# Expert second layer: regrouping the last two hidden blocks by token block, with a per-block handoff to the bias, weighting and scatter-add steps

A Trainium2 kernel in raw Bass, reviewed for correctness before it was run.

## The reference

~~~python
import numpy as np
import jax
import jax.numpy as jnp
def _softmax(x, axis=-1):
    return jax.nn.softmax(x, axis=axis)
def _gelu(x):
    return jax.nn.gelu(x, approximate=True)
def _silu(x):
    return jax.nn.silu(x)
def _sigmoid(x):
    return jax.nn.sigmoid(x)
def _layernorm(x, axis=-1, eps=1e-05):
    m = jnp.mean(x, axis=axis, keepdims=True)
    v = jnp.var(x, axis=axis, keepdims=True)
    return (x - m) / jnp.sqrt(v + eps)
def _scatter_add(tgt, idx, src, axis=0):
    return tgt.at[idx].add(src)
def _segment_sum(src, seg, n):
    return jax.ops.segment_sum(src, seg, n)
kernel_name = 'mk_seq_preln_d1_jaxref_r4_629980'
def setup_inputs(seed: int=0):
    np.random.seed(seed)
    _w = jnp.asarray
    def _L0_attn_setup():
        import jax, jax.numpy as jnp
        import numpy as np
        HID = 512
        HEADS = 16
        HD = HID // HEADS
        EPS = 1e-06
        def _heads(x, b, s):
            return x.reshape(b, s, HEADS, HD).transpose(0, 2, 1, 3)
        key = jax.random.key(seed)
        ks = jax.random.split(key, 9)
        s = 1.0 / np.sqrt(HID)
        return {'hidden_states': jax.random.normal(ks[0], (4, 1024, HID), jnp.float32), 'q_w': jax.random.normal(ks[1], (HID, HID), jnp.float32) * s, 'q_b': jnp.zeros((HID,), jnp.float32), 'k_w': jax.random.normal(ks[2], (HID, HID), jnp.float32) * s, 'k_b': jnp.zeros((HID,), jnp.float32), 'v_w': jax.random.normal(ks[3], (HID, HID), jnp.float32) * s, 'v_b': jnp.zeros((HID,), jnp.float32), 'o_w': jax.random.normal(ks[4], (HID, HID), jnp.float32) * s, 'o_b': jnp.zeros((HID,), jnp.float32)}
    _L0_attn_in = _L0_attn_setup()
    def _L0_ffn_setup():
        import math
        import jax, jax.numpy as jnp
        import numpy as np
        NUM_EXPERTS = 8
        TOP_K = 2
        CAP_FACTOR = 1.25
        D_MODEL = 512
        D_HIDDEN = 2048
        B, S = (4, 512)
        key = jax.random.key(seed)
        ks = jax.random.split(key, 6)
        x = jax.random.normal(ks[0], (B, S, D_MODEL), dtype=jnp.float32)
        gating_w = jax.random.normal(ks[1], (D_MODEL, NUM_EXPERTS), dtype=jnp.float32) * (1.0 / math.sqrt(D_MODEL))
        w1 = jax.random.normal(ks[2], (NUM_EXPERTS, D_MODEL, D_HIDDEN), dtype=jnp.float32) * (1.0 / math.sqrt(D_MODEL))
        b1 = jnp.zeros((NUM_EXPERTS, D_HIDDEN), dtype=jnp.float32)
        w2 = jax.random.normal(ks[3], (NUM_EXPERTS, D_HIDDEN, D_MODEL), dtype=jnp.float32) * (1.0 / math.sqrt(D_HIDDEN))
        b2 = jnp.zeros((NUM_EXPERTS, D_MODEL), dtype=jnp.float32)
        return {'x': x, 'gating_w': gating_w, 'w1': w1, 'b1': b1, 'w2': w2, 'b2': b2}
    _L0_ffn_in = _L0_ffn_setup()
    _d = {'L0_attn_hidden_states': _L0_attn_in['hidden_states'], 'L0_attn_q_w': _L0_attn_in['q_w'], 'L0_attn_q_b': _L0_attn_in['q_b'], 'L0_attn_k_w': _L0_attn_in['k_w'], 'L0_attn_k_b': _L0_attn_in['k_b'], 'L0_attn_v_w': _L0_attn_in['v_w'], 'L0_attn_v_b': _L0_attn_in['v_b'], 'L0_attn_o_w': _L0_attn_in['o_w'], 'L0_attn_o_b': _L0_attn_in['o_b'], 'L0_ffn_gating_w': _L0_ffn_in['gating_w'], 'L0_ffn_w1': _L0_ffn_in['w1'], 'L0_ffn_b1': _L0_ffn_in['b1'], 'L0_ffn_w2': _L0_ffn_in['w2'], 'L0_ffn_b2': _L0_ffn_in['b2']}
    _x0 = _d['L0_attn_hidden_states']
    _d['L0_attn_hidden_states'] = jax.random.normal(jax.random.fold_in(jax.random.key(seed), 1), (4, 1024, 512), dtype=_x0.dtype)
    del _x0
    return _d
def reference(L0_attn_hidden_states, L0_attn_q_w, L0_attn_q_b, L0_attn_k_w, L0_attn_k_b, L0_attn_v_w, L0_attn_v_b, L0_attn_o_w, L0_attn_o_b, L0_ffn_gating_w, L0_ffn_w1, L0_ffn_b1, L0_ffn_w2, L0_ffn_b2):
    def _L0_attn_ref(hidden_states, q_w, q_b, k_w, k_b, v_w, v_b, o_w, o_b):
        import jax, jax.numpy as jnp
        import numpy as np
        HID = 512
        HEADS = 16
        HD = HID // HEADS
        EPS = 1e-06
        def _heads(x, b, s):
            return x.reshape(b, s, HEADS, HD).transpose(0, 2, 1, 3)
        b, s, _ = hidden_states.shape
        q = _heads(hidden_states @ q_w.T + q_b, b, s)
        k = _heads(hidden_states @ k_w.T + k_b, b, s)
        v = _heads(hidden_states @ v_w.T + v_b, b, s)
        qp = jax.nn.elu(q) + 1.0
        kp = jax.nn.elu(k) + 1.0
        kv = jnp.einsum('bhsd,bhse->bhde', kp, v)
        z = jnp.einsum('bhsd,bhd->bhs', qp, kp.sum(axis=2))[..., None]
        attn = jnp.einsum('bhsd,bhde->bhse', qp, kv) / (z + EPS)
        out = attn.transpose(0, 2, 1, 3).reshape(b, s, HID)
        return out @ o_w.T + o_b
    def _L0_ffn_ref(x, gating_w, w1, b1, w2, b2):
        import math
        import jax, jax.numpy as jnp
        import numpy as np
        NUM_EXPERTS = 8
        TOP_K = 2
        CAP_FACTOR = 1.25
        D_MODEL = 512
        D_HIDDEN = 2048
        B, S = (4, 512)
        b, s, d = x.shape
        x_flat = x.reshape(-1, d)
        T = x_flat.shape[0]
        num_items = T * TOP_K
        capacity = int(math.ceil(num_items / NUM_EXPERTS * CAP_FACTOR))
        gates = jax.nn.softmax(x_flat @ gating_w, axis=-1)
        topk_w, topk_idx = jax.lax.top_k(gates, TOP_K)
        norm_w = topk_w / (jnp.sum(topk_w, axis=-1, keepdims=True) + 1e-08)
        flat_e = topk_idx.reshape(-1)
        flat_t = jnp.repeat(jnp.arange(T, dtype=jnp.int32), TOP_K)
        flat_w = norm_w.reshape(-1)
        onehot = (flat_e[:, None] == jnp.arange(NUM_EXPERTS)[None, :]).astype(jnp.int32)
        pos_all = jnp.cumsum(onehot, axis=0) - 1
        position = jnp.take_along_axis(pos_all, flat_e[:, None].astype(jnp.int32), axis=1)[:, 0]
        valid = position < capacity
        pos_scatter = jnp.where(valid, position, capacity)
        buf = jnp.zeros((NUM_EXPERTS, capacity, d), dtype=x.dtype)
        buf = buf.at[flat_e, pos_scatter].set(x_flat[flat_t], mode='drop')
        h = jnp.maximum(jnp.einsum('ecd,edh->ech', buf, w1) + b1[:, None, :], 0.0)
        out_e = jnp.einsum('ech,ehd->ecd', h, w2) + b2[:, None, :]
        pos_gather = jnp.minimum(position, capacity - 1)
        gathered = out_e[flat_e, pos_gather]
        w_eff = jnp.where(valid, flat_w, 0.0)
        out_flat = jnp.zeros_like(x_flat).at[flat_t].add(gathered * w_eff[:, None])
        return out_flat.reshape(b, s, d)
    x = L0_attn_hidden_states
    x = x + _L0_attn_ref(_layernorm(x, axis=-1), L0_attn_q_w, L0_attn_q_b, L0_attn_k_w, L0_attn_k_b, L0_attn_v_w, L0_attn_v_b, L0_attn_o_w, L0_attn_o_b)
    x = x + _L0_ffn_ref(_layernorm(x, axis=-1), L0_ffn_gating_w, L0_ffn_w1, L0_ffn_b1, L0_ffn_w2, L0_ffn_b2)
    return x
_drawn_inputs = setup_inputs
def setup_inputs(seed=0):
    import zlib
    import numpy as np
    out = dict(_drawn_inputs(seed))
    spreads = {'L0_attn_q_b': (0.0, 0.685),
     'L0_attn_k_b': (0.0, 0.8),
     'L0_attn_v_b': (0.0, 0.1),
     'L0_attn_o_b': (0.0, 0.1),
     'L0_ffn_b1': (0.0, 0.1),
     'L0_ffn_b2': (0.0, 0.1)}
    factors = {'L0_attn_q_w': 3.376}
    for name, (base, spread) in spreads.items():
        noise = np.random.default_rng([zlib.crc32(name.encode()), seed]).standard_normal(out[name].shape)
        drawn = base * np.exp(spread * noise) if base else spread * noise
        out[name] = jnp.asarray(drawn.astype(out[name].dtype))
    for name, factor in factors.items():
        out[name] = (out[name] * factor).astype(out[name].dtype)
    return out
~~~

## The kernel before

This version passed the check below.

Parts that the change does not touch are left out, as marked.

~~~python
from contextlib import ExitStack
import concourse.bass as bass
from concourse import mybir
F32 = mybir.dt.float32
F32R = mybir.dt.float32r
I32 = mybir.dt.int32
ALU = mybir.AluOpType
ACT = mybir.ActivationFunctionType
AX = mybir.AxisListType
P = 128
HEAD_DIM = 32
LN_EPS = 1e-5
Z_EPS = 1e-6
W_EPS = 1e-8
CAPACITY_NUM, CAPACITY_DEN = 5, 4
TOP_K = 2
PAD = 1024
PAD_SLOTS = 512
def moe_block(nc, x_in, wq_t, bq, wk_t, bk, wv_t, bv, wo_t, bo, gate_w, w1, b1, w2, b2, out):
    B, S, D = x_in.shape
    E, _, HID = w1.shape
    T = B * S
    NT = S // P
    KC = D // P
    G = KC
    HPG = P // HEAD_DIM
    CAP = T * TOP_K * CAPACITY_NUM // (E * CAPACITY_DEN)
    STRIDE = CAP + P
    SLOTS = E * STRIDE
    BT = 4
    TT = BT * P
    MC = HID // P
    PAIRS = MC // 2
    HB = S // 512
    R = NT * E
    ROUTE_STEPS = 36 + NT
    TPE = 3
    XRING = 4
    RRING = 3
    QSLOTS = 3
# ... lines 41 to 43 left out
    normed = nc.dram_tensor("normed", [T + PAD, D], F32).ap()
    normed_t = normed[0:T, :].rearrange("(b t p) d -> b t p d", b=B, p=P)
    table = nc.dram_tensor("slot_table", [SLOTS + PAD_SLOTS, 2], F32).ap()
    ctx = ExitStack()
    with ctx:
        def sb(name, shape, dt=F32, scope=ctx):
            return scope.enter_context(nc.sbuf_tensor(name, shape, dt))
        def sem(name):
            return ctx.enter_context(nc.semaphore(name))
        bank = [ctx.enter_context(nc.psum_tensor(f"bank{i}", [P, 512], F32)) for i in range(8)]
# ... lines 54 to 57 left out
        FOURS, EXTRA, BEFORE, PACKED, COUNT = range(5)
# ... lines 59 to 174 left out
        NTILES = B * NT
        W = P + HPG
        Z0 = 3 * R
        QC = HB * KC
        N_ATT = B * QC
        MATRICES = "vkqo"
        MATRIX_STEPS = (2, 2, 5, 8)
        STATS, NORM, TURN_X, VK, KV, QUERY = 0, 1, 2, 3, 4, 6
        RESIDUAL, NUM, TURN_A, OUT, TURN_N, LOGIT = 13, 13, 14, 15, 16, 16
        KVD = NT + KV
        ROUTE = NT + LOGIT
        STEPS = NTILES + LOGIT
        LAST_KEYS = NTILES + VK - OUT
        COUNTS, SCATTER = 3, 5
        EARLY_BATCHES = 2
        EARLY_TABLE = (EARLY_BATCHES - 1) * NT + ROUTE + SCATTER + 4
        EARLY_TURN = {EARLY_TABLE + 3: (0, 1), EARLY_TABLE + 4: (2, 3)}
        EARLY_W1 = {EARLY_TABLE - 1: 0, EARLY_TABLE + 5: 1}
        EARLY_W1_AT = {2 * j - 4: j for j in range(2, PAIRS)}
        EARLY_W2_AT = {2 * j - 1: j for j in range(1, PAIRS)}
        def tile_at(t, lag):
            v = t - lag
            return v if 0 <= v < NTILES else None
        def batch_at(t, lag):
            b, rest = divmod(t - lag, NT)
            return b if rest == 0 and 0 <= b < B else None
        def logit_bank(b):
            return bank[5] if b < B - 1 else bank[3]
        def out_bank(v):
            return bank[7] if v < LAST_KEYS else bank[2] if v < NTILES - NT else bank[4]
        def q_slot(half):
            return (half + 1) % QSLOTS
        carrier = n_("carrier")
        planned, plan_ready = n_("planned"), n_("plan_ready")
        def carry(eng):
            eng.sem_inc(carrier, 1)
        def tiles_of(eng, e):
            n = eng.value_load(plan[0:1, slice(e, e + 1) if isinstance(e, int) else bass.ds(e, 1)],
                               min_val=0, max_val=64 * (TPE * E + 1) + 63)
            return (n >> 4) & 3, (n >> 2) & 3, n & 3, n >> 6
        def matrix_half(m, half):
            return stage[:, m % 2, 1024 * half:1024 * (half + 1)].rearrange("p (c d) -> p c d", c=KC // 2)
        def alloc_b():
            names = {}
# ... lines 219 to 227 left out
            b("et_lo", [P, KC, TT], F32R)
            b("xg", [P, BT, D])
            b("h32", [P, 2, TT])
            b("h_hi", [P, 4, TT], F32R)
            b("h_lo", [P, 4, TT], F32R)
            raw("w2_raw", [P, MC, D])
            b("w2_lo", [P, MC, D], F32R)
            b("w2_hi", [P, MC, D], F32R)
            b("ys", [P, BT, D])
            return names
        pa.close()
        nb = alloc_b()
        w1_hi, w1_lo, w2_hi, w2_lo = (nb[k] for k in ("w1_hi", "w1_lo", "w2_hi", "w2_lo"))
        w1_raw, w2_raw = nb["w1_raw"], nb["w2_raw"]
        xg, et_hi, et_lo, h32, h_hi, h_lo = (nb[k] for k in ("xg", "et_hi", "et_lo", "h32", "h_hi", "h_lo"))
        ys = nb["ys"]
        w1_landed = [n_(f"w1_landed{j}") for j in range(PAIRS)]
        w2_landed = [n_(f"w2_landed{j}") for j in range(PAIRS)]
        w1_split_hi, w1_ready = n_("w1_split_hi"), n_("w1_ready")
        w2_split_hi, w2_ready = n_("w2_split_hi"), n_("w2_ready")
        b1_landed, b1_copied = n_("b1_landed"), n_("b1_copied")
        b2_landed = n_("b2_landed")
        tabg_landed, tabs_copied = n_("tabg_landed"), n_("tabs_copied")
        gathered = [n_(f"gathered{i}") for i in range(BT)]
        added = [n_(f"added{i}") for i in range(BT)]
        adds_done = n_("adds_done")
        et_full, et_split_hi, et_ready = n_("et_full"), n_("et_split_hi"), n_("et_ready")
        h_full, h32_done, h_split_hi, h_ready = n_("h_full"), n_("h32_done"), n_("h_split_hi"), n_("h_ready")
        mm2_done = n_("mm2_done")
        y_read, y_done = n_("y_read"), n_("y_done")
        ctx.enter_context(pb)
        h_bank = bank[1:3]
        et_bank = bank[3:5]
        y_bank = [bank[i] for i in (0, 5, 6, 7)]
        LAG = 2
        TURN = 11
        EARLY_NEXT = 13
        W1_AT = {2 * j + 4: j for j in range(6)}
        W2_AT = {2 * j + 7: j for j in range(5)}
        block = ctx.enter_context(nc.Block())
        @block.sync
        def _(sp):
            def load_x(v):
                if v >= XRING:
                    sp.wait_ge(xn_done, v - XRING + 1)
                sp.dma_start(xb[:, v % XRING, :], xrows[v // NT, v % NT]).then_inc(x_landed[v % XRING], 16)
            def load_residual(v):
                if v >= RRING:
                    sp.wait_ge(x1_done, v - RRING + 1)
                sp.dma_start(xr[:, v % RRING, :], xrows[v // NT, v % NT]).then_inc(r_landed[v % RRING], 16)
            def load_matrix(m, w):
                if m >= 2:
                    sp.wait_ge(st_lo, 2 * (m - 1))
# ... lines 281 to 309 left out
            def load_w1(e, j):
                w1v = w1[e] if isinstance(e, int) else w1[bass.ds(e, 1)].rearrange("a d h -> (a d) h")
                sp.dma_start(w1_raw[:, :, 256 * j:256 * (j + 1)],
                             w1v[:, 256 * j:256 * (j + 1)].rearrange("(c p) h -> p c h", p=P)) \
                    .then_inc(w1_landed[j], 16)
            def load_w2(e, j):
                w2v = w2[e] if isinstance(e, int) else w2[bass.ds(e, 1)].rearrange("a h d -> (a h) d")
                sp.dma_start(w2_raw[:, 2 * j:2 * j + 2, :],
                             w2v[256 * j:256 * (j + 1), :].rearrange("(c p) d -> p c d", p=P)) \
                    .then_inc(w2_landed[j], 16)
            def load_b2(e):
                b2v = b2[e:e + 1, :] if isinstance(e, int) else b2[bass.ds(e, 1), :]
                sp.dma_start(b2_cur[:], b2v.rearrange("a d -> (a d)").partition_broadcast(P)).then_inc(b2_landed, 16)
            for t in range(1, STEPS):
# ... lines 324 to 333 left out
                if t == NTILES + KV:
                    sp.wait_ge(k_full, NTILES)
                    for j in range(PAIRS):
                        load_w1(0, j)
                    load_b2(0)
# ... lines 339 to 347 left out
            sp.wait_ge(o_full, NTILES)
            for j in range(5, PAIRS):
                load_w2(0, j)
            sp.wait_ge(plan_ready, 1)
            with sp.Fori(0, E - 1) as e:
                _, _, extra, before = tiles_of(sp, e)
                g = before + extra
                for s in range(1, MC + LAG, 2):
                    if s < MC:
                        sp.wait_ge(h_full, MC * g + s + 1)
                        carry(sp)
                        load_w1(e + 1, s // 2)
                    if s > LAG:
                        sp.wait_ge(mm2_done, MC * g + s - LAG + 1 + 4)
                        carry(sp)
                        load_w2(e + 1, s // 2 - 1)
                sp.wait_ge(y_read, BT * (g + 1) + 1)
                carry(sp)
                load_b2(e + 1)
        @block.gpsimd
        def _(pool):
# ... lines 369 to 396 left out
            def load_table(e, t):
                at_ = (slice(e, e + 1) if isinstance(e, int) else bass.ds(e, 1),
                       slice(t, t + 1) if isinstance(t, int) else bass.ds(t, 1))
                first = pool.value_load(rows[0:1, at_[0], at_[1], 0], min_val=0, max_val=SLOTS + PAD_SLOTS - 3 * P)
                last = pool.value_load(rows[0:1, at_[0], at_[1], 1], min_val=0, max_val=SLOTS + PAD_SLOTS - P)
                carry(pool)
                nc.gpsimd.dma_start(tab_g[:, 0:3, :], table[bass.ds(first, 3 * P), :].rearrange("(h p) c -> p h c", p=P)) \
                    .then_inc(tabg_landed, 16)
                nc.gpsimd.dma_start(tab_g[:, 3, :], table[bass.ds(last, P), :]).then_inc(tabg_landed, 16)
            def gather(g):
                pool.wait_ge(tabg_landed, 32 * (g + 1))
                pool.wait_ge(et_full, KC * g + 1)
                carry(pool)
                for h in range(BT):
                    nc.gpsimd.indirect_dma_start(
                        out=xg[:, h, :], out_offset=None, in_=normed,
                        in_offset=bass.IndirectOffsetOnAxis(ap=tab_g[:, h, 0:1].bitcast(I32), axis=0),
                    ).then_inc(gathered[h], 16)
            def keep_table(g):
                for h in range(BT):
                    pool.wait_ge(gathered[h], 16 * (g + 1))
                carry(pool)
                nc.gpsimd.tensor_copy(tab_s[:], tab_g[:]).then_inc(tabs_copied, 1)
                pool.wait_ge(tabs_copied, g + 1)
            def add_rows(g):
                pool.wait_ge(y_done, BT * (g + 1))
                carry(pool)
                for h in range(BT):
                    nc.gpsimd.indirect_dma_start(
                        out=out, out_offset=bass.IndirectOffsetOnAxis(ap=tab_s[:, h, 0:1].bitcast(I32), axis=0),
                        in_=ys[:, h, :], in_offset=None, compute_op=ALU.add,
                    ).then_inc(added[h], 16)
                for h in range(BT):
                    pool.wait_ge(added[h], 16 * (g + 1))
                pool.sem_inc(adds_done, 1)
            pool.sem_inc(adds_done, 1)
            def scatter(b, c, first):
                pool.wait_ge(rec_done, TOP_K * b + c + 1)
                for i in range(first, first + NT // 2):
                    nc.gpsimd.indirect_dma_start(
                        out=table, out_offset=bass.IndirectOffsetOnAxis(ap=slot_i[:, c, i:i + 1], axis=0),
                        in_=rec[:, c, i, :], in_offset=None, bounds_check=SLOTS - 1, oob_is_err=False,
                    ).then_inc(scattered[(NT * c + i) % 4], 16)
            def scatter_landed(b):
                for q in range(4):
                    pool.wait_ge(scattered[q], 16 * (TOP_K * NT // 4) * (b + 1))
                pool.sem_inc(recs_free, 1)
            for t in range(STEPS):
                v = tile_at(t, RESIDUAL)
                if v is not None:
                    if v == 0:
                        pool.wait_ge(small_landed, 80)
                    pool.wait_ge(r_landed[v % RRING], 16 * (v // RRING + 1))
# ... lines 450 to 469 left out
                if t == EARLY_TABLE + 1:
# ... lines 471 to 475 left out
                    pool.wait_ge(tabg_landed, 32)
                    for h in range(BT):
                        nc.gpsimd.indirect_dma_start(
                            out=xg[:, h, :], out_offset=None, in_=normed[0:EARLY_BATCHES * S, :],
# ... lines 480 to 486 left out
            for c in range(TOP_K):
                for first in (0, NT // 2):
                    scatter(B - 1, c, first)
            scatter_landed(B - 1)
            for i in range(2):
# ... lines 492 to 514 left out
        def _(act):
# ... lines 516 to 527 left out
            def w2_split(e, j):
                act.wait_ge(w2_landed[j], 16 * e + 16)
                nc.scalar.activation(w2_hi[:, 2 * j:2 * j + 2, :], w2_raw[:, 2 * j:2 * j + 2, :], ACT.Copy) \
                    .then_inc(w2_split_hi, 1)
            def rows_hi(g, k):
                act.wait_ge(et_full, KC * g + k + 2)
                src = h_bank[k % 2] if isinstance(g, int) and g == 0 else et_bank[k % 2]
                nc.scalar.activation(et_hi[:, k, :], src[:], ACT.Copy).then_inc(et_split_hi, 1)
            def y_weight(g, h):
                act.wait_ge(tabs_copied, g + 1)
                act.wait_ge(y_read, BT * g + h + 2)
                nc.scalar.activation(ys[:, h, :], ys[:, h, :], ACT.Copy, scale=tab_s[:, h, 1:2]).then_inc(y_done, 1)
            def b1_load(e, before):
                src = b1_all[:, e, :] if isinstance(e, int) else b1_all[:, bass.ds(e, 1), :].rearrange("p a c -> p (a c)")
                act.wait_ge(h32_done, MC * before + 2)
                carry(act)
                nc.scalar.activation(b1_cur[:], src, ACT.Copy).then_inc(b1_copied, 1)
                act.wait_ge(b1_copied, e + 1)
                carry(act)
            def relu(g, mm):
                act.wait_ge(h_full, MC * g + mm + 1)
                act.wait_ge(h_ready, MC * g + mm + 1)
                nc.scalar.activation(h32[:, mm % 2, :], h_bank[mm % 2][:], ACT.Relu, bias=b1_cur[:, mm:mm + 1]) \
                    .then_inc(h32_done, 1)
            def tile(e, g, final, last):
                split = final and not last
                for mm in range(4, MC):
# ... lines 555 to 559 left out
                tile_end(e, g, split, last)
            def tile_end(e, g, split, last):
                act.wait_ge(h_full, MC * (g + 1))
                rows_hi(g + 1, 0)
                rows_hi(g + 1, 1)
# ... lines 565 to 584 left out
            for t in range(STEPS):
# ... lines 586 to 626 left out
                if r is not None:
                    act.wait_ge(q_full, r + 1)
                    if r == 0:
                        act.wait_ge(bq_ready, 2)
                    else:
                        act.wait_ge(qp_done, r)
                    nc.scalar.activation(qe[:], bank[1][:], ACT.Relu, scale=-1.0, bias=bq_neg[:, r % KC:r % KC + 1]) \
# ... lines 634 to 659 left out
            early_weights(1)
            for mm in range(2, MC):
                relu(0, mm)
                early_weights(mm)
            act.wait_ge(plan_ready, 1)
            tile_end(0, 0, False, False)
            def expert(e, last):
                _, _, extra, before = tiles_of(act, e)
                with act.Fori(0, TPE - 1) as t:
                    with act.If(t < extra):
                        tile(e, before + t, False, False)
                tile(e, before + extra, True, last)
            with act.Fori(0, E - 1) as e:
                expert(e, False)
            expert(E - 1, True)
        @block.vector
        def _(dve):
            ve_ = nc.vector
            dve.sem_inc(h_ready, 2)
            dve.sem_inc(y_read, 1)
            dve.sem_inc(et_ready, 1)
# ... lines 681 to 700 left out
            def matrix_lo(m):
                for half in range(2):
                    two = slice(2 * half, 2 * half + 2)
                    dve.wait_ge(st_hi, 2 * m + half + 1)
                    ve_.tensor_tensor(wlo[MATRICES[m]][:, two, :], matrix_half(m, half),
                                      whi[MATRICES[m]][:, two, :].bitcast(F32), ALU.subtract).then_inc(st_lo, 1)
            def split_lo(src, dst, hi, done):
                ve_.tensor_tensor(dst, src[:].rearrange("p (c t) -> p c t", c=KC), hi.bitcast(F32),
                                  ALU.subtract).then_inc(done, 1)
            def w1_lo_part(e, j):
                dve.wait_ge(w1_split_hi, PAIRS * e + j + 1)
                cols = slice(256 * j, 256 * (j + 1))
                ve_.tensor_tensor(w1_lo[:, :, cols], w1_raw[:, :, cols], w1_hi[:, :, cols].bitcast(F32),
                                  ALU.subtract).then_inc(w1_ready, 1)
            def w2_lo_part(e, j):
                dve.wait_ge(w2_split_hi, PAIRS * e + j + 1)
                two = slice(2 * j, 2 * j + 2)
                ve_.tensor_tensor(w2_lo[:, two, :], w2_raw[:, two, :], w2_hi[:, two, :].bitcast(F32),
                                  ALU.subtract).then_inc(w2_ready, 1)
            def rows_lo(g, k):
                dve.wait_ge(et_split_hi, KC * g + k + 1)
                src = h_bank[k % 2] if isinstance(g, int) and g == 0 else et_bank[k % 2]
                ve_.tensor_tensor(et_lo[:, k, :], src[:], et_hi[:, k, :].bitcast(F32), ALU.subtract) \
                    .then_inc(et_ready, 1)
            def y_bias(e, g):
                dve.wait_ge(b2_landed, 16 * (e + 1))
                dve.wait_ge(adds_done, g + 1)
                for h in range(BT):
                    dve.wait_ge(mm2_done, MC * (g + 1) + 4)
                    ve_.tensor_tensor(ys[:, h, :], y_bank[h][:], b2_cur[:], ALU.add).then_inc(y_read, 1)
            def hidden(g, mm):
                v = MC * g + mm
                dve.wait_ge(h32_done, v + 3)
                dve.wait_ge(mm2_done, v + 1)
                ve_.tensor_copy(h_hi[:, mm % 4, :], h32[:, mm % 2, :]).then_inc(h_split_hi, 1)
                dve.wait_ge(h_split_hi, v + 1)
                ve_.tensor_tensor(h_lo[:, mm % 4, :], h32[:, mm % 2, :], h_hi[:, mm % 4, :].bitcast(F32),
                                  ALU.subtract).then_inc(h_ready, 1)
            def tile(e, g, final, last):
                split = final and not last
                for mm in range(4, MC):
                    hidden(g, mm)
                    if split and mm in W1_AT:
                        w1_lo_part(e + 1, W1_AT[mm])
                    if split and mm in W2_AT:
                        w2_lo_part(e + 1, W2_AT[mm])
                tile_end(e, g, split, last)
            def tile_end(e, g, split, last):
                rows_lo(g + 1, 0)
                rows_lo(g + 1, 1)
                rows_lo(g + 1, 2)
                rows_lo(g + 1, 3)
                if split:
                    w1_lo_part(e + 1, 6)
                    w2_lo_part(e + 1, 5)
                y_bias(e, g)
                if last:
                    return
                hidden(g + 1, 0)
                if split:
# ... lines 761 to 839 left out
            def attention(v):
                dve.wait_ge(num_full, v + 1)
                sides = ((bank[6][:, 0:(G - 1) * W], slice(0, G - 1)), (bank[5][:, Z0:Z0 + W], slice(G - 1, G)))
                for src, gs in sides:
                    ve_.tensor_scalar(zi[:, 0, gs, :], src.rearrange("p (g c) -> p g c", c=W)[:, :, P:W], Z_EPS,
# ... lines 845 to 852 left out
                for src, gs in sides:
                    ng = gs.stop - gs.start
                    ins = ve_.tensor_tensor(
                        at[:, v % 2, P * gs.start:P * gs.stop].rearrange("p (g h c) -> p g h c", h=HPG, c=HEAD_DIM),
                        src.rearrange("p (g c) -> p g c", c=W)[:, :, 0:P].rearrange("p g (h c) -> p g h c", h=HPG),
                        zi[:, 1, gs, :].unsqueeze(3).to_broadcast([P, ng, HPG, HEAD_DIM]), ALU.mult)
                ins.then_inc(at_done, 1)
            PARTS = (1, 6, 8, NT + 4, 9, 8)
            def stepper(b, part):
                k = [ROUTE_STEPS * b + sum(PARTS[:part]), 0]
                def step(ins):
                    k[1] += 1
                    ins.then_inc(route, 1)
                    dve.wait_ge(route, k[0] + k[1])
                return step, k
# ... lines 868 to 1031 left out
            k = [0]
            def planning(ins):
                k[0] += 1
                ins.then_inc(planned, 1)
                dve.wait_ge(planned, k[0])
            rows_of = plan_f[:, COUNT, 0:E]
# ... lines 1038 to 1043 left out
            planning(ve_.memset(fours, -3.0))
            for blocks, test in ((3, ALU.is_gt), (4, ALU.is_le), (6, ALU.is_gt), (7, ALU.is_gt), (8, ALU.is_le),
                                 (8, ALU.is_le), (9, ALU.is_gt)):
                planning(ve_.scalar_tensor_tensor(out=fours, in0=rows_of, scalar=float(blocks * P), in1=fours,
                                                  op0=test, op1=ALU.add))
            for blocks in (4, 8):
                planning(ve_.scalar_tensor_tensor(out=extra, in0=rows_of, scalar=float(blocks * P), in1=extra,
                                                  op0=ALU.is_gt, op1=ALU.add))
            for e in range(E):
# ... lines 1053 to 1069 left out
            dve.wait_ge(plan_ready, 1)
            for mm in range(6, MC):
                hidden(0, mm)
                early_weights(mm)
            tile_end(0, 0, False, False)
            def expert(e, last):
                _, _, extra_, before = tiles_of(dve, e)
                with dve.Fori(0, TPE - 1) as t:
                    with dve.If(t < extra_):
                        tile(e, before + t, False, False)
                tile(e, before + extra_, True, last)
            with dve.Fori(0, E - 1) as e:
                expert(e, False)
            expert(E - 1, True)
        @block.tensor
        def _(pe):
            mm_ = nc.tensor.matmul
            pe.sem_inc(mm2_done, 4)
            pe.sem_inc(et_full, 1)
            pe.wait_ge(const_done, 3)
            pe.wait_ge(dconst_done, 3)
            def product(out_, left, right, n, first=True, last=True):
                for c in range(n):
                    lh, ll = left(c)
                    rh, rl = right(c)
                    mm_(out_, lh, rh, start=(first and c == 0), stop=False)
                    mm_(out_, lh, rl, start=False, stop=False)
                    ins = mm_(out_, ll, rh, start=False, stop=(last and c == n - 1))
                return ins
            def turn(dst, src):
                for c in range(KC):
                    ins = nc.tensor.transpose(dst[:, P * c:P * (c + 1)], src[:, P * c:P * (c + 1)], ident[:])
                return ins
            def rows_turned(g, k0):
                if k0 == 0:
                    for h in range(BT):
                        pe.wait_ge(gathered[h], 16 * (g + 1))
                pe.wait_ge(et_ready, KC * g + k0 + 1)
                for k in (k0, k0 + 1):
                    for h in range(BT):
                        ins = nc.tensor.transpose(et_bank[k % 2][:, P * h:P * (h + 1)], xg[:, h, P * k:P * (k + 1)],
                                                  ident[:])
                    ins.then_inc(et_full, 1)
            def rows_turned_early(k):
                if k == 0:
                    for h in range(BT):
                        pe.wait_ge(gathered[h], 16)
                    pe.wait_ge(qp_done, N_ATT)
                    pe.wait_ge(x1_done, NTILES - NT)
                if k >= 2:
                    pe.wait_ge(et_ready, k)
                for h in range(BT):
                    ins = nc.tensor.transpose(h_bank[k % 2][:, P * h:P * (h + 1)], xg[:, h, P * k:P * (k + 1)], ident[:])
                ins.then_inc(et_full, 1)
            def first_layer(e, g, s, blocks):
                if s % 2 == 0:
                    pe.wait_ge(w1_ready, PAIRS * e + s // 2 + 1)
                pe.wait_ge(h32_done, MC * g + s + 1)
                if s == 0:
                    pe.wait_ge(et_ready, KC * g + KC + 1)
                cols = slice(P * s, P * (s + 1))
                product(h_bank[s % 2][:, 0:P * blocks], lambda k: (w1_hi[:, k, cols], w1_lo[:, k, cols]),
                        lambda k: (et_hi[:, k, 0:P * blocks], et_lo[:, k, 0:P * blocks]), KC).then_inc(h_full, 1)
            def second_layer(e, g, n, blocks):
                if n % 2 == 0:
                    pe.wait_ge(w2_ready, PAIRS * e + n // 2 + 1)
                pe.wait_ge(h_ready, MC * g + n + 3)
                if n == 0:
                    pe.wait_ge(y_read, BT * g + 1)
                for h in range(blocks):
                    toks = slice(P * h, P * (h + 1))
                    ins = product(y_bank[h][:], lambda k: (h_hi[:, n % 4, toks], h_lo[:, n % 4, toks]),
                                  lambda k: (w2_hi[:, n, :], w2_lo[:, n, :]), 1, first=(n == 0), last=(n == MC - 1))
                ins.then_inc(mm2_done, 1)
            def tile(e, g, blocks):
                for s in range(MC + LAG):
                    if s < MC:
                        first_layer(e, g, s, blocks)
                    if s == TURN:
                        rows_turned(g + 1, 0)
                    if s >= LAG:
                        second_layer(e, g, s - LAG, blocks)
                    if s == MC:
                        rows_turned(g + 1, 2)
            def counts(b):
                pe.wait_ge(cnt_done, b + 1)
                c2 = cnt[:].rearrange("p t e -> p (t e)")
                mm_(logit_bank(b)[:, R:2 * R], upper[:], c2, start=True, stop=True)
                mm_(logit_bank(b)[:, 2 * R:3 * R], ones[:], c2, start=True, stop=True).then_inc(cum_full, 1)
            def routing_bank(t, cums_before):
                if t > NUM:
                    pe.wait_ge(at_done, min(NTILES, t - NUM))
                if t >= ROUTE:
                    pe.wait_ge(lg_read, min(B - 1, (t - ROUTE) // NT + 1))
                if cums_before >= ROUTE + COUNTS:
                    pe.wait_ge(cum_read, min(B - 1, (cums_before - ROUTE - COUNTS) // NT + 1))
            for t in range(STEPS):
                v = tile_at(t, VK)
                if v is not None:
                    toks = slice(P * (v % NT), P * (v % NT + 1))
                    rows_ = lambda k: (xt_hi[:, k, toks], xt_lo[:, k, toks])
                    pe.wait_ge(st_lo, 2)
                    pe.wait_ge(xt_lo_done, v + 1)
                    if v >= 1:
                        pe.wait_ge(v_done, v)
                    product(bank[2][:], rows_, lambda k: (whi["v"][:, k, :], wlo["v"][:, k, :]), KC).then_inc(v_full, 1)
                b = batch_at(t, ROUTE + COUNTS)
                if b is not None:
                    routing_bank(t, t - 1)
# ... lines 1179 to 1188 left out
                if v is not None:
# ... lines 1190 to 1194 left out
                    if v >= NTILES - NT:
                        pe.wait_ge(kvd_done, 2 * B)
                    product(out_bank(v)[:], lambda k: (at_hi[:, v % 2, k, :], at_lo[:, v % 2, k, :]),
                            lambda k: (whi["o"][:, k, :], wlo["o"][:, k, :]), KC).then_inc(o_full, 1)
                v = tile_at(t, TURN_N)
                if v is not None:
# ... lines 1201 to 1206 left out
                if v is not None:
# ... lines 1208 to 1211 left out
                    elif v >= 1:
                        pe.wait_ge(kt_done, v)
                    product(bank[1][:], rows_, lambda k: (whi["k"][:, k, :], wlo["k"][:, k, :]), KC).then_inc(k_full, 1)
                v = tile_at(t, TURN_A)
                if v is not None:
# ... lines 1217 to 1222 left out
                if t == NTILES + LOGIT - 1:
                    first_layer(0, 0, 1, BT)
                v = tile_at(t, LOGIT)
                if v is not None:
# ... lines 1227 to 1234 left out
                    for k in range(KC):
                        ins = mm_(logit_bank(b)[:, E * i:E * (i + 1)], nt[:, k, :], gw[:, k, :], start=(k == 0),
                                  stop=(k == KC - 1))
                    ins.then_inc(lg_full, 1)
                v = tile_at(t, NUM)
                if v is not None:
# ... lines 1241 to 1245 left out
                    for g in range(G):
                        q_ = qp[:, q_slot(half), g, P * (v % 4):P * (v % 4 + 1)]
                        dst = bank[6][:, W * g:W * (g + 1)] if g < G - 1 else bank[5][:, Z0:Z0 + W]
                        ins = mm_(dst, q_, kvd[:, b % 2, g, :], start=True, stop=True)
                    ins.then_inc(num_full, 1)
                v = tile_at(t, KV)
                if v is not None:
# ... lines 1253 to 1257 left out
                    for g in range(G):
                        dst = bank[3 + g // 2][:, (P + 1) * (g % 2):(P + 1) * (g % 2 + 1)]
                        ins = mm_(dst, kp[:, v % 2, P * g:P * (g + 1)], vx[:, v % 2, g, :],
                                  start=(i == 0 and g % 2 == 0), stop=(i == NT - 1), skip_group_check=True)
                    ins.then_inc(kv_acc, 1)
                r = tile_at(t, QUERY)
                if r is not None:
                    o, h = r % KC, (r // KC) % HB
                    pe.wait_ge(st_lo, 6)
                    pe.wait_ge(xt_lo_done, 4 * (r // KC) + 4)
                    pe.wait_ge(kt_done, min(NTILES, t - VK + 1))
                    if r >= 1:
                        pe.wait_ge(qp_done, r)
                    product(bank[1][:], lambda k: (whi["q"][:, k, P * o:P * (o + 1)], wlo["q"][:, k, P * o:P * (o + 1)]),
                            lambda k: (xt_hi[:, k, 512 * h:512 * (h + 1)], xt_lo[:, k, 512 * h:512 * (h + 1)]),
                            KC).then_inc(q_full, 1)
                for k in EARLY_TURN.get(t, ()):
                    rows_turned_early(k)
                if t == NTILES + LOGIT - 2:
                    first_layer(0, 0, 0, BT)
            for s in range(2, MC + LAG):
                if s < MC:
                    first_layer(0, 0, s, BT)
                if s == EARLY_NEXT:
                    pe.wait_ge(cum_read, B)
                    rows_turned(1, 0)
                second_layer(0, 0, s - LAG, BT)
                if s == 3:
                    counts(B - 1)
                if s == MC:
                    rows_turned(1, 2)
            pe.wait_ge(plan_ready, 1)
            with pe.Fori(0, E) as e:
                fours, threes, _, before = tiles_of(pe, e)
                with pe.Fori(0, 2) as t:
                    with pe.If(t < fours):
                        tile(e, before + t, BT)
                with pe.Fori(0, TPE) as t:
                    with pe.If(t < threes):
                        tile(e, before + fours + t, BT - 1)
_INS = ["hidden_states", "q_w", "q_b", "k_w", "k_b", "v_w", "v_b", "o_w", "o_b"]
_FFN = ["gating_w", "w1", "b1", "w2", "b2"]
def kernel(**inputs):
    import numpy as _np
    import concourse.bacc as _bacc
    from concourse import mybir as _mybir
    from concourse.bass_utils import run_bass_kernel_spmd as _run
    nc = _bacc.Bacc("TRN2", target_bir_lowering=False, num_devices=1)
    arrays, args = {}, []
    for name in [f"L0_attn_{n}" for n in _INS] + [f"L0_ffn_{n}" for n in _FFN]:
        a = _np.asarray(inputs[name])
        if name in ("L0_attn_q_w", "L0_attn_k_w", "L0_attn_v_w", "L0_attn_o_w"):
            a = a.T
        a = _np.ascontiguousarray(a)
        arrays[f"{name}_dram"] = a
        args.append(nc.dram_tensor(f"{name}_dram", a.shape, _mybir.dt.from_np(a.dtype), kind="ExternalInput").ap())
    x = inputs["L0_attn_hidden_states"]
    b, s, d = x.shape
    out = nc.dram_tensor("out_dram", (b * s + PAD, d), _mybir.dt.float32, kind="ExternalOutput").ap()
    moe_block(nc, *args, out)
    r = _run(nc, [arrays], core_ids=[0])
    return r.results[0]["out_dram"][0:b * s].reshape(b, s, d)
~~~

## The change

The change shortens the tail of each expert tile. The last two hidden blocks of the second matmul are run token block by token block, so the output banks of token blocks 0 and 1 finish before the others. A new semaphore, `y_full`, announces those two. The vector engine can then add the bias early, and the GpSimd queue issues each block's accumulate DMA as soon as that block is weighted, while the tensor engine still works on the remaining blocks.

~~~diff
--- before.py
+++ after.py
@@ -252,9 +252,9 @@
         added = [n_(f"added{i}") for i in range(BT)]
         adds_done = n_("adds_done")
         et_full, et_split_hi, et_ready = n_("et_full"), n_("et_split_hi"), n_("et_ready")
         h_full, h32_done, h_split_hi, h_ready = n_("h_full"), n_("h32_done"), n_("h_split_hi"), n_("h_ready")
-        mm2_done = n_("mm2_done")
+        mm2_done, y_full = n_("mm2_done"), n_("y_full")
         y_read, y_done = n_("y_read"), n_("y_done")
         ctx.enter_context(pb)
         h_bank = bank[1:3]
         et_bank = bank[3:5]
@@ -418,11 +418,11 @@
                 carry(pool)
                 nc.gpsimd.tensor_copy(tab_s[:], tab_g[:]).then_inc(tabs_copied, 1)
                 pool.wait_ge(tabs_copied, g + 1)
             def add_rows(g):
-                pool.wait_ge(y_done, BT * (g + 1))
-                carry(pool)
                 for h in range(BT):
+                    pool.wait_ge(y_done, BT * g + h + 1)
+                    carry(pool)
                     nc.gpsimd.indirect_dma_start(
                         out=out, out_offset=bass.IndirectOffsetOnAxis(ap=tab_s[:, h, 0:1].bitcast(I32), axis=0),
                         in_=ys[:, h, :], in_offset=None, compute_op=ALU.add,
                     ).then_inc(added[h], 16)
@@ -725,9 +725,12 @@
             def y_bias(e, g):
                 dve.wait_ge(b2_landed, 16 * (e + 1))
                 dve.wait_ge(adds_done, g + 1)
                 for h in range(BT):
-                    dve.wait_ge(mm2_done, MC * (g + 1) + 4)
+                    if h < 2:
+                        dve.wait_ge(y_full, 2 * g + h + 1)
+                    else:
+                        dve.wait_ge(mm2_done, MC * (g + 1) + 4)
                     ve_.tensor_tensor(ys[:, h, :], y_bank[h][:], b2_cur[:], ALU.add).then_inc(y_read, 1)
             def hidden(g, mm):
                 v = MC * g + mm
                 dve.wait_ge(h32_done, v + 3)
@@ -1129,29 +1132,41 @@
                     pe.wait_ge(et_ready, KC * g + KC + 1)
                 cols = slice(P * s, P * (s + 1))
                 product(h_bank[s % 2][:, 0:P * blocks], lambda k: (w1_hi[:, k, cols], w1_lo[:, k, cols]),
                         lambda k: (et_hi[:, k, 0:P * blocks], et_lo[:, k, 0:P * blocks]), KC).then_inc(h_full, 1)
+            def block_product(n, h):
+                toks = slice(P * h, P * (h + 1))
+                return product(y_bank[h][:], lambda k: (h_hi[:, n % 4, toks], h_lo[:, n % 4, toks]),
+                               lambda k: (w2_hi[:, n, :], w2_lo[:, n, :]), 1, first=(n == 0), last=(n == MC - 1))
             def second_layer(e, g, n, blocks):
                 if n % 2 == 0:
                     pe.wait_ge(w2_ready, PAIRS * e + n // 2 + 1)
                 pe.wait_ge(h_ready, MC * g + n + 3)
                 if n == 0:
                     pe.wait_ge(y_read, BT * g + 1)
                 for h in range(blocks):
-                    toks = slice(P * h, P * (h + 1))
-                    ins = product(y_bank[h][:], lambda k: (h_hi[:, n % 4, toks], h_lo[:, n % 4, toks]),
-                                  lambda k: (w2_hi[:, n, :], w2_lo[:, n, :]), 1, first=(n == 0), last=(n == MC - 1))
+                    ins = block_product(n, h)
                 ins.then_inc(mm2_done, 1)
+            def second_layer_end(e, g, blocks):
+                pe.wait_ge(w2_ready, PAIRS * e + PAIRS)
+                pe.wait_ge(h_ready, MC * g + MC + 2)
+                for h in range(blocks):
+                    block_product(MC - 2, h)
+                    ins = block_product(MC - 1, h)
+                    if h < 2:
+                        ins.then_inc(y_full, 1)
+                ins.then_inc(mm2_done, 2)
             def tile(e, g, blocks):
                 for s in range(MC + LAG):
                     if s < MC:
                         first_layer(e, g, s, blocks)
                     if s == TURN:
                         rows_turned(g + 1, 0)
-                    if s >= LAG:
+                    if LAG <= s < MC:
                         second_layer(e, g, s - LAG, blocks)
                     if s == MC:
                         rows_turned(g + 1, 2)
+                        second_layer_end(e, g, blocks)
             def counts(b):
                 pe.wait_ge(cnt_done, b + 1)
                 c2 = cnt[:].rearrange("p t e -> p (t e)")
                 mm_(logit_bank(b)[:, R:2 * R], upper[:], c2, start=True, stop=True)
@@ -1280,13 +1295,15 @@
                     first_layer(0, 0, s, BT)
                 if s == EARLY_NEXT:
                     pe.wait_ge(cum_read, B)
                     rows_turned(1, 0)
-                second_layer(0, 0, s - LAG, BT)
+                if s < MC:
+                    second_layer(0, 0, s - LAG, BT)
                 if s == 3:
                     counts(B - 1)
                 if s == MC:
                     rows_turned(1, 2)
+                    second_layer_end(0, 0, BT)
             pe.wait_ge(plan_ready, 1)
             with pe.Fori(0, E) as e:
                 fours, threes, _, before = tiles_of(pe, e)
                 with pe.Fori(0, 2) as t:
~~~

## The check

The check is the build for the chip, then a run in the instruction-level simulator with its race detector on. The run must end, and the outputs must be finite and agree with the reference within bounds. The ways it can end:

A. it passes
B. a data race: two accesses to the same memory (SBUF, PSUM or DRAM) that nothing orders, a PSUM bank conflict among them
C. a semaphore race: a wait that different increments can meet, or an increment or clear that is not ordered with a wait and can change what the wait sees
D. deadlock or hang: instructions wait on each other for ever, whether the build finds the cycle, the simulator stops, or the run times out
E. NaN or inf turns up in an output or on the way
F. wrong values: finite, but they differ from the reference by more than the check allows
G. a read of memory that was never written or still holds another tile's data, or an access out of bounds
H. the build refuses the kernel: no space, an operand or instruction that the hardware rules do not allow, or a check of the builder such as low-precision accumulation
I. the chip stops the program with an error

## The review, before the run

Constants: MC = 16, KC = 4, BT = 4, LAG = 2, PAIRS = 8. A tile has 3 or 4 blocks.

**`mm2_done`.**
- It starts at 4. `LAG <= s < MC` runs n = 0..13, which gives 16g+18, and `ins.then_inc(mm2_done, 2)` brings it to 16g+20, the same total as before.
- `hidden(g+1, 0)` and `hidden(g+1, 1)` need 16g+17 and 16g+18, so n = 12 and 13 are done.
- `hidden(g+1, 2)` needs 16g+19, which only the final +2 meets. By then the reads of `h_hi` slots 2 and 3 (n = 14, 15) are complete.
- SP's load of part 6 needs 16g+18, and part 7 needs 16g+20. No weights are replaced early.

**`y_full`.** There are two increments per tile, because every tile has at least three blocks. Tile 0 goes through `second_layer_end(0, 0, BT)`. The waits `2 * g + h + 1` ask for 2g+1 and 2g+2, so the counts match across tiles. Blocks 2 and 3 still wait for 16(g+1)+4.

**PSUM.**
- `y_bank` is banks 0, 5, 6, 7. While DVE reads bank 0, the tile's remaining products on PE write bank 5 or later; while DVE reads bank 5, they write 6 or 7.
- `y_full` sits on the last matmul into its bank, and matmuls complete in order.
- The next tile's n = 0 still waits for `y_read` at 4(g+1)+1.
- With three blocks, bank 7 holds old finite data, as before.
- Accumulation order within each bank is still n = 0..15, with `start` only at n = 0. Transposes go to banks 3 and 4 and cannot clear bits in the y banks.

**Deadlock from moving `rows_turned(g + 1, 2)` ahead of n = 14.**
- It waits for `et_ready` at 4(g+1)+3, that is `rows_lo(g+1, 0)` and `rows_lo(g+1, 1)`.
- On DVE these follow `hidden(g, 15)`, which needs `mm2_done` at 16g+16 (n = 11 done).
- Weight parts up to `W2_AT[15]` = 4 need `mm2_done` at 16g+14. Parts up to `W1_AT[14]` = 5 need `h_full` at 16g+12.
- ACT needs `h_full` at 16(g+1), reached at s = 15, and the turn at s = 11.
- Nothing in this chain needs n = 14 or 15. Tile 0 has the same chain, with the turn at s = 13.
- The waits in `second_layer_end` (8e+8 and 16g+18) equal the old ones for n = 14 and n = 15.

**`ys`, `tab_s` and the scatter-add.**
- ACT raises `y_done` once per block. Pool waits for 4g+h+1 before reading `ys[:, h, :]`, so the weighted write is ordered before each DMA.
- Pool still passes y_done = 4g+4 before finishing `add_rows`, so ACT's reads of `tab_s` precede the next `keep_table`.
- `adds_done` still follows all four `added[h]` waits, so `y_bias(g+1)` cannot overwrite rows in flight.
- The four accumulate DMAs could already overlap each other. Their rows and offsets do not change, so there is no new DRAM overlap.
- Each new register-valued wait on Pool keeps the `carry(pool)` convention. `carrier` is not awaited in the code shown.

**Shapes and names.** `block_product` keeps the slices and dtypes of the old loop. No new memory is used, and there is one more semaphore.

**Least trusted place.** `ins.then_inc(mm2_done, 2)` puts an increment of two on a compute instruction. The Trainium skill's main page ("Trainium Kernel Development and Optimization") says compute semaphores increment by 1. The shown code uses larger non-DMA amounts only through `sem_inc`. A strict builder could refuse it. `sem_inc(mm2_done, 4)` shows that immediate additions exist, and no wait directly precedes that matmul, since the waits sit before the first matmul of the group. A refusal is possible but less likely than acceptance.

Chances: A 81%, B 4%, C 2%, D 3%, E 0.5%, F 2%, G 1%, H 6%, I 0.5%.
Forecast: A.

## The result

The version passed the check. It also gave the right result on a Trainium2 chip.

## An earlier try

An earlier version of this change deadlocked:

~~~text
DeadlockException: Deadlock detected!
simulate(): machine quiescent with 32 timeline(s) still parked — deadlock:
  core 0 I-10167: parked on DeviceAcquire { device: Engine { engine: PE, component: WAIT_STAGE }, role: OTHER, parts: DeviceParts { mask: 65535, mode: 0 } }
  core 0 I-10167: parked on SemWait { wait: SyncWait { sync_type: semaphore, id: 225, ant_name: Some("h32_done"), wait_mode: sem_ge_reg, wait_value: None, wait_reg: Some("PE_tmp_10164") }, receive_overhead_ns: 29 }
  core 0 I-10168: parked on DeviceAcquire { device: Engine { engine: PE, component: WAIT_STAGE }, role: OTHER, parts: DeviceParts { mask: 65535, mode: 0 } }
  core 0 I-10169: parked on DeviceAcquire { device: Engine { engine: PE, component: WAIT_STAGE }, role: OTHER, parts: DeviceParts { mask: 65535, mode: 0 } }
  core 0 I-10170: parked on DeviceAcquire { device: Engine { engine: PE, component: WAIT_STAGE }, role: OTHER, parts: DeviceParts { mask: 65535, mode: 0 } }
  core 0 I-10171: parked on DeviceAcquire { device: Engine { engine: PE, component: WAIT_STAGE }, role: OTHER, parts: DeviceParts { mask: 65535, mode: 0 } }
[cut]
~~~

From that version to this one:

~~~diff
--- before.py
+++ after.py
@@ -720,19 +720,22 @@
             def rows_lo(g, k):
                 dve.wait_ge(et_split_hi, KC * g + k + 1)
                 src = h_bank[k % 2] if isinstance(g, int) and g == 0 else et_bank[k % 2]
                 ve_.tensor_tensor(et_lo[:, k, :], src[:], et_hi[:, k, :].bitcast(F32), ALU.subtract) \
                     .then_inc(et_ready, 1)
             def y_bias(e, g):
                 dve.wait_ge(b2_landed, 16 * (e + 1))
                 dve.wait_ge(adds_done, g + 1)
                 for h in range(BT):
-                    dve.wait_ge(y_full, BT * g + h + 1)
+                    if h < 2:
+                        dve.wait_ge(y_full, 2 * g + h + 1)
+                    else:
+                        dve.wait_ge(mm2_done, MC * (g + 1) + 4)
                     ve_.tensor_tensor(ys[:, h, :], y_bank[h][:], b2_cur[:], ALU.add).then_inc(y_read, 1)
             def hidden(g, mm):
                 v = MC * g + mm
                 dve.wait_ge(h32_done, v + 3)
                 dve.wait_ge(mm2_done, v + 1)
                 ve_.tensor_copy(h_hi[:, mm % 4, :], h32[:, mm % 2, :]).then_inc(h_split_hi, 1)
                 dve.wait_ge(h_split_hi, v + 1)
                 ve_.tensor_tensor(h_lo[:, mm % 4, :], h32[:, mm % 2, :], h_hi[:, mm % 4, :].bitcast(F32),
                                   ALU.subtract).then_inc(h_ready, 1)
~~~

## Which parts matter

Each of these was run through the same check:

- the change without its part at lines 422 to 729 (from `pool.wait_ge(y_done, BT * (g + 1))`) of the kernel before: passed the check

## Why

**`y_full` counts.** This is where the earlier try failed. `second_layer_end` raises `y_full` only under `if h < 2:`, so each tile adds two, whether it has three or four blocks. After tile g the count is 2g+2. The waits `2 * g + h + 1` ask for 2g+1 and 2g+2, which that tile supplies. Blocks 2 and 3 use `mm2_done`.

The earlier try had the same tensor-engine code and asked for `BT * g + h + 1` for every block. In tile 0 the third wait asks for 3, while tile 0 supplies 2. By code order the cycle is this:
- The next `y_full` increment sits in tile 1's `second_layer_end`, after that tile's `first_layer` waits on `h32_done`.
- `h32_done` comes from `relu` on ACT. `relu` needs `h_ready` from `hidden`, and `y_weight` needs `y_read`.
- DVE supplies both, but its `hidden(g + 1, 0)` stands after `y_bias`, where DVE is held.

The printed report shows PE parked on `h32_done` with a register wait value, which fits. The part with DVE is cut, so DVE's position is counted, not printed. Changing only these waits made the version pass.

**`mm2_done` total.** It starts at 4, and n = 0..13 bring it to 16g+18. `ins.then_inc(mm2_done, 2)` brings it to 16g+20, the value that `MC * (g + 1) + 4` asks for. An increment of one would leave it at 19 after tile 0, where 20 is asked for, and hold blocks 2 and 3 there (not run). `hidden(g+1, 2)` asks for 16g+19, so it now waits for the end of both last hidden blocks. By then `h_hi` and `h_lo` slots 2 and 3 have been read.

**PSUM.** The increment of `y_full` is on the block's n = 15 product, the last matmul into that bank in the tile. `y_bank` uses banks 0, 5, 6 and 7, so DVE reads a different bank from the one PE writes next. Had the increment been on the n = 14 product, DVE could have read an incomplete sum while PE still wrote the bank (not run). The next tile's n = 0 still waits for `y_read` at `BT * g + 1`.

**Order of the turn and the end.** `rows_turned(g + 1, 2)` now runs before n = 14. It needs `rows_lo(g+1, 0)` and `rows_lo(g+1, 1)`, which stand after `hidden(g, 15)` on DVE. That needs `mm2_done` at 16g+16, reached with n = 11. Nothing in this chain needs n = 14 or 15.

**Scatter-add.** Pool waits `y_done` at `BT * g + h + 1` before each block's DMA. ACT raises `y_done` on the weighted write of that block. `adds_done` still follows all four `added[h]` waits, so the next tile's bias writes into `ys` stay behind the DMAs.

**What the runs settle.** The whole change passes. The tensor-engine regrouping also passes with the old handoff lines, so the new order of products and the increment of two pass the check without them. Neither handoff part was run without the other, and no run shows how much time the change saves. The calls of `y_weight` lie in left-out lines, so their order over the blocks rests on the passing run.

## On a chip

The version gave the right result on a Trainium2 chip, so the increment of two on a matmul and the new order hold there for that run. A matter to check apart from the new waits is lost additions: the Trainium skill's page "DMA: Bandwidth & Descriptors" says that a write to the same bytes that lands between an accumulating DMA's read and its own write is lost. The four `added[h]` DMAs of a tile are not ordered against each other, before or after the change, so this rests on their rows being distinct wherever the result is kept.

## The review in hindsight

The forecast was right. The deciding step was "There are two increments per tile, because every tile has at least three blocks", followed by the check that 2g+1 and 2g+2 match. That is the count the earlier try got wrong. The deadlock section also held: it followed the chain behind the moved `rows_turned` to n = 11 and found nothing that needs n = 14 or 15.

The place it trusted least, `ins.then_inc(mm2_done, 2)`, turned out harmless. The builder accepted it, and the run without the handoff lines also contained it. The review gave reasons for accepting it and put a refusal of any kind at 6%.

One claim was firmer than the printed code: "ACT raises `y_done` once per block" depends on calls in left-out lines, and a count in `y_done` names a block only if those calls run in block order.

## What to carry to other kernels

When a change splits one completion signal into finer ones, count the increments per trip at the producer, check that each trip makes the same number, and check that the waits on that semaphore use that number as their stride. The earlier try here used a stride of four against two increments per tile and deadlocked. When several steps are folded into one, add up the old increments and check each waiter, including those that asked for a value in between. When a semaphore stands for a particular block, check that the increment sits on the last instruction that writes that block.
